# A change to a kernel

A Trainium2 kernel in raw Bass. Each change is traced through the code before it is run; then its result is given, and at the end why.

## The inputs

From the reference program:

~~~python
kernel_name = 'mk_conv_preact_d2_conv_nhwc1024_r4_2fc4df'
~~~

The reference program's inputs, by name, type and shape:

~~~text
x: float32 [4, 16, 16, 256]
L0_conv_w_in: float32 [8, 16]
L0_conv_w_qk: float32 [256, 128]
L0_conv_w_out: float32 [16, 8]
L0_conv_rel_bias: float32 [32, 8]
L1_conv_w_qkv: float32 [768, 256]
L1_conv_w_out: float32 [256, 256]
~~~

## The kernel

This version passes the check below. Parts that the changes do not touch are left out, as marked.

~~~python
import math
from contextlib import ExitStack
import numpy as np
import concourse.bass as bass
from concourse import mybir
F32 = mybir.dt.float32
F32R = mybir.dt.float32r
ALU = mybir.AluOpType
ACT = mybir.ActivationFunctionType
AX = mybir.AxisListType
P = 128
BATCH, HEIGHT, WIDTH, CH = 4, 16, 16, 256
TOK = HEIGHT * WIDTH
TT = TOK // P
CT = CH // P
HD = 16
HA = 8
HB = 16
CHUNK = 4 * WIDTH
NCH = TOK // CHUNK
GRP = 32
GC = CH // GRP
EPS = 1e-5
SCALE = HD ** -0.5
LOWEST = float(np.finfo(np.float32).min)
NBUCKET = 32
MAXDIST = 32
UNITS = 2 * BATCH
BLK = 8
BW = 512
TOEP = CH + P
NDIAG = 512
C_ID, C_GRP, C_SUB, C_HEAD, C_QUAD, C_HALF, C_PAIR, C_LOW = (0, P, 2 * P) + tuple(2 * P + HD + n for n in (0, 8, 12, 14, 18))
C_END = C_LOW + 1
# ... lines 35 to 46 left out
    half, exact = NBUCKET // 2, NBUCKET // 4
# ... lines 48 to 52 left out
def build(nc, x, w_in, w_qk, w_outa, rel_bias, w_qkv, w_outb, consts, buckets, out):
    with ExitStack() as ctx:
        def sb(name, shape, dt=F32):
            return ctx.enter_context(nc.sbuf_tensor(name, shape, dt))
        def sem(name):
            return ctx.enter_context(nc.semaphore(name))
        X = sb("X", [P, BATCH, TT, CH])
# ... lines 60 to 65 left out
        Rs = sb("Rs", [P, BATCH, GRP])
        eps = sb("eps", [P, 1])
        warm = sb("warm", [P, 2])
        avg = sb("avg", [P, P])
        con = sb("con", [P, C_END])
        minus = sb("minus", [P, P], F32R)
        rb = sb("rb", [NBUCKET, HA])
        Km = sb("Km", [P, 2, 4, TOK], F32R)
        Tk = sb("Tk", [P, HA, TOEP])
        Tq = sb("Tq", [P, HA, TOEP])
        win = sb("win", [HA, HEIGHT])
        wouta = sb("wouta", [HEIGHT, HA])
        WinK = sb("WinK", [P, TT, P])
        WoutK = sb("WoutK", [P, TT, P])
        WQh, WQl, WKh, WKl = (sb(n, [P, 2, P], F32R) for n in ("WQh", "WQl", "WKh", "WKl"))
        WTh = sb("WTh", [P, CT, 3 * CH], F32R)
        WTl = sb("WTl", [P, CT, 3 * CH], F32R)
        WoT = sb("WoT", [P, 2, CH])
        XRh = sb("XRh", [P, CH], F32R)
        XRl = sb("XRl", [P, CH], F32R)
        QH = sb("QH", [P, 2, CH], F32R)
        QF = sb("QF", [P, 2, CH])
        KF = sb("KF", [P, 2, CH])
        Qst = sb("Qst", [P, 2, 2, CH], F32R)
        MRING = 11
        QM = sb("QM", [P, MRING, CH], F32R)
        KH = sb("KH", [P, 2, 2, CH], F32R)
        KL = sb("KL", [P, 2, 2, CH], F32R)
        VA = sb("VA", [P, 3, 2, HA, 32])
        XT = sb("XT", [P, CT, TOK])
        XTh = sb("XTh", [P, CT, TOK], F32R)
        XTl = sb("XTl", [P, CT, TOK], F32R)
        bst = sb("bst", [P, CT, 6])
        agg = sb("agg", [P, CT, 2])
        gm = sb("gm", [P, CT])
# ... lines 101 to 106 left out
        KORDER = (0, 0, 1, 2, 3, 2, 1)
        WINDOW = (0, 1, 5, 3)
# ... lines 109 to 111 left out
        QRING = 3
        Qk = sb("Qk", [P, QRING, BW])
        VB = sb("VB", [P, 2, NCH, HB, 32])
        PT = sb("PT", [P, BLK, BW])
# ... lines 116 to 122 left out
        NM = sb("NM", [P, 2, 32])
        DRING = 3
        D = sb("D", [P, DRING, BW], F32R)
        OS = sb("OS", [P, 2, BW])
        RC = sb("RC", [P, 2, 16])
        ON = sb("ON", [P, 2, 2, P])
        OT = sb("OT", [P, 2, 2, P])
        Y = sb("Y", [P, 2, CH])
        bank = [ctx.enter_context(nc.psum_tensor(f"bank{n}", [P, BW], F32)) for n in range(8)]
        S_BANK, Z_BANK, O_BANK, F_BANK, G_BANK = 0, 2, 4, 6, 7
        rows = nc.dram_tensor("bias_rows", (HA, NDIAG), F32, kind="Internal").ap()
# ... lines 134 to 137 left out
        TPARTS = 4
        toep_in = [sem(f"toep_in{n}") for n in range(TPARTS)]
        y_out = [sem(f"y_out{half}") for half in range(2)]
        fills, dve_fills = sem("fills"), sem("dve_fills")
        rounded = sem("rounded")
        spread_ready = sem("spread_ready")
        small_done, small_ready = sem("small_done"), sem("small_ready")
        diag_done, diag_ready = sem("diag_done"), sem("diag_ready")
        wqk_done, wqk_ready = sem("wqk_done"), sem("wqk_ready")
        wb_done, wb_ready, wl_ready = sem("wb_done"), sem("wb_ready"), sem("wl_ready")
        tq_done, tq_ready = sem("tq_done"), sem("tq_ready")
        part_ready, mean_done, mu_ready = sem("part_ready"), sem("mean_done"), sem("mu_ready")
        cent_ready, cent_pool, sq_ready = sem("cent_ready"), sem("cent_pool"), sem("sq_ready")
        part2_ready, var_done, sd_ready, rs_ready = sem("part2_ready"), sem("var_done"), sem("sd_ready"), sem("rs_ready")
        xn_dve, xn_pool = sem("xn_dve"), sem("xn_pool")
        xr_done, xr_ready, xrl_ready = sem("xr_done"), sem("xr_ready"), sem("xrl_ready")
        q_done, k_done, v_done = sem("q_done"), sem("k_done"), sem("v_done")
        qh_ready, kh_ready, q_ready, k_ready, v_ready = (sem(n) for n in ("qh_ready", "kh_ready", "q_ready", "k_ready", "v_ready"))
        vx_ready = sem("vx_ready")
        xt_done, gm_done, gv_done, xt_ready, xf_ready, xl_ready = (sem(n) for n in ("xt_done", "gm_done", "gv_done", "xt_ready", "xf_ready", "xl_ready"))
        agg_ready, mom_ready, gve_ready, grs_ready, gnb_ready = (sem(n) for n in ("agg_ready", "mom_ready", "gve_ready", "grs_ready", "gnb_ready"))
        stat_step = sem("stat_step")
        s_done, max_ready, da_ready, d_ready = (sem(n) for n in ("s_done", "max_ready", "da_ready", "d_ready"))
        km_ready, qk_ready = sem("km_ready"), sem("qk_ready")
        zb_ready, qm_ready = sem("zb_ready"), sem("qm_ready")
        z_done, p_ready, pv_done, os_ready = sem("z_done"), sem("p_ready"), sem("pv_done"), sem("os_ready")
        t1_done, rc_ready, on_ready, t2_done, ot_ready, f_done = (sem(n) for n in ("t1_done", "rc_ready", "on_ready", "t2_done", "ot_ready", "f_done"))
        res_ready = sem("res_ready")
        block = ctx.enter_context(nc.Block())
        def is_a(i):
            return i < BATCH
        def halves(i):
            return i + 1 if is_a(i) else BATCH + 2 * (i - BATCH + 1)
        def grouped(t, b):
            return t[:, b].rearrange("p t (g c) -> p t g c", c=GC)
        def spread(t, b):
            return t[:, b].unsqueeze(1).unsqueeze(3).to_broadcast([P, TT, GRP, GC])
        def v_total(i):
            return i + 1 if is_a(i) else BATCH + 2 * (i - BATCH + 1)
        LAG = 4
        STEPS = UNITS * BLK + 12
        IN_A, IN_B = range(BATCH), range(BATCH, UNITS)
        XR_A, Q_A, K_A, V_A = -8, -6, -4, -2
        XT_B, GM_B, GV_B, Q_B, K_B, V_B = -9, -8, -7, -4, -3, -2
        FINISH = [(range(UNITS - 1), (10, 13), (12, 15), (13, 16), (15, 18)),
                  (range(UNITS - 1, UNITS), (10, 13), (12, 15), (13, 16), (14, 17))]
        def units_a(units):
            return [i for i in units if i in IN_A]
        def units_b(units):
            return [i for i in units if i in IN_B]
        def due(t, when, units):
            i, rest = divmod(t - when, BLK)
            return [i] if rest == 0 and i in units else []
        AHEAD = 2
        GROUPS = [(0, 1), (1, 2), (2, BATCH)]
        SUM_BANK = [O_BANK + 1, O_BANK, O_BANK + 1]
        @block.sync
        def _(sp):
# ... lines 196 to 198 left out
            for b in range(1, BATCH):
                sp.dma_start(X[:, b], x[b].rearrange("(t p) c -> p t c", p=P)).then_inc(x_in[b], 16)
            sp.wait_ge(diag_ready, 1)
            sp.dma_start(rows, diag).then_inc(rows_out, 16)
            sp.wait_ge(rows_out, 16)
            for n in range(TPARTS):
                h0, h1 = n * HA // TPARTS, (n + 1) * HA // TPARTS
                sp.dma_start(Tk[:, h0:h1, :], bass.AP(rows.tensor, h0 * NDIAG, [[1, P], [NDIAG, h1 - h0], [1, TOEP]])).then_inc(toep_in[n], 16)
            sp.dma_start(wqkv, w_qkv.rearrange("(a p) c -> p a c", p=P)).then_inc(wqkv_in, 16)
            sp.dma_start(woutb, w_outb.rearrange("(a p) c -> p a c", p=P)).then_inc(woutb_in, 16)
# ... lines 209 to 216 left out
        def _(pool):
            pool.wait_ge(win_in, 16)
            nc.gpsimd.tensor_copy(wins, win[:].unsqueeze(2).to_broadcast([HA, HEIGHT, WIDTH])).then_inc(spread_ready, 1)
            pool.wait_ge(wouta_in, 16)
            nc.gpsimd.tensor_copy(woutas, wouta[:].unsqueeze(2).to_broadcast([HEIGHT, HA, HD])).then_inc(spread_ready, 1)
            nc.gpsimd.memset(VA[:, :, :, :, HD:], 1.0).then_inc(fills, 1)
            nc.gpsimd.memset(mhalf[:], -0.5).then_inc(fills, 1)
            for n in range(2):
                pool.wait_ge(fills, 2 + 3 * n)
                nc.gpsimd.memset(VB[:, n, 1:, :, HD:], 1.0).then_inc(fills, 1)
                pool.wait_ge(fills, 3 + 3 * n)
                nc.gpsimd.memset(VB[0:CHUNK, n, 0, :, HD:], 1.0).then_inc(fills, 1)
                pool.wait_ge(fills, 4 + 3 * n)
                nc.gpsimd.memset(VB[CHUNK:, n, 0], 0.0).then_inc(fills, 1)
            pool.wait_ge(fills, 8)
            def center(g):
                pool.wait_ge(mu_ready, g)
                for b in range(*GROUPS[g]):
                    nc.gpsimd.tensor_tensor(grouped(Xc, b), grouped(X, b), spread(Mu, b), op=ALU.subtract).then_inc(cent_pool, 1)
            def scale(g, b):
                pool.wait_ge(rs_ready, g + 1)
                nc.gpsimd.tensor_tensor(grouped(Xn, b)[:, :, ::-1, ::-1], grouped(Xc, b), spread(Rs, b), op=ALU.mult).then_inc(xn_pool, 1)
            def diagonal(i, u):
                idx = i * BLK + u
                pool.wait_ge(max_ready, idx + 1)
                if idx >= DRING:
                    pool.wait_ge(z_done, idx - DRING + 1)
                nc.gpsimd.tensor_tensor(D[:, idx % DRING, 0:CH].rearrange("p (h q) -> p h q", h=2),
                                        con[:, C_ID:C_ID + P].unsqueeze(1).to_broadcast([P, 2, P]),
                                        NM[:, i % 2, 2 * u:2 * u + 2].unsqueeze(2).to_broadcast([P, 2, P]), op=ALU.mult).then_inc(da_ready, 1)
            def high_and_low(i):
                pool.wait_ge(qh_ready, i + 1)
                if i >= 2:
                    pool.wait_ge(qm_ready, BLK * (i - 1))
                nc.gpsimd.tensor_tensor(Qst[:, i % 2], QF[:], QH[:].bitcast(F32), op=ALU.add).then_inc(q_ready, 1)
            def low_keys(i):
                pool.wait_ge(kh_ready, i + 1)
                nc.gpsimd.tensor_tensor(KL[:, i % 2], KF[:], KH[:, i % 2].bitcast(F32), op=ALU.subtract).then_inc(k_ready, 1)
            def head_queries(i, u):
                b, idx = i - BATCH, (i - BATCH) * BLK + u
                c, g = u // 2, u % 2
                if u == 0:
                    pool.wait_ge(qh_ready, i + 1)
                if idx >= QRING:
                    pool.wait_ge(z_done, i * BLK + u - QRING + 1)
                nc.gpsimd.tensor_tensor(
                    Qk[:, idx % QRING, :].rearrange("p (a v q) -> p v a q", a=4, v=2),
                    Qn[:, b % 2, g, c * CHUNK:(c + 1) * CHUNK].unsqueeze(1).unsqueeze(1).to_broadcast([P, 2, 4, CHUNK]),
                    con[:, C_HEAD:C_HEAD + 8].rearrange("p (v a) -> p v a", v=2).unsqueeze(3).to_broadcast([P, 2, 4, CHUNK]),
                    op=ALU.mult).then_inc(qk_ready, 1)
            def scale_b(b):
                if b:
                    pool.wait_ge(xf_ready, b)
                pool.wait_ge(gve_ready, b + 1)
                nc.gpsimd.tensor_tensor(grs[:], gve[:], mhalf[:], op=ALU.pow).then_inc(grs_ready, 1)
            def window_values(b, ahead):
                n = b % 2
                pool.wait_ge(v_ready, v_total(BATCH + b))
                pool.wait_ge(grs_ready, b + 1)
                if ahead < BATCH * BLK:
                    pool.wait_ge(da_ready, ahead + 1)
                else:
                    pool.wait_ge(qk_ready, ahead - BATCH * BLK + 1)
                nc.gpsimd.tensor_copy(VB[0:CHUNK, n, 0, :, 0:HD], VB[0:CHUNK, n, 1, :, 0:HD]).then_inc(vx_ready, 1)
                pool.wait_ge(vx_ready, 3 * b + 1)
                nc.gpsimd.tensor_copy(VB[0:CHUNK, n, 2, :, 0:HD], VB[0:CHUNK, n, 3, :, 0:HD]).then_inc(vx_ready, 1)
                pool.wait_ge(vx_ready, 3 * b + 2)
                nc.gpsimd.tensor_copy(VB[CHUNK:, n, 2, :, 0:HD], VB[CHUNK:, n, 1, :, 0:HD]).then_inc(vx_ready, 1)
                pool.wait_ge(vx_ready, 3 * b + 3)
            center(1)
            center(2)
# ... lines 288 to 305 left out
        def _(pe):
            ident = con[:, C_ID:C_ID + P]
            def small_weights():
                pe.wait_ge(con_in, 16)
                pe.wait_ge(spread_ready, 2)
                small = bank[Z_BANK]
                for t in range(TT):
                    lhs = wins[:, t * 8:(t + 1) * 8, :].rearrange("h c f -> h (c f)")
                    nc.tensor.matmul(small[:, t * HA:(t + 1) * HA], lhs, con[0:HA, C_ID:C_ID + HA], start=True, stop=True)
                lhs = woutas.rearrange("c h f -> c (h f)")
                nc.tensor.matmul(small[:, 64:64 + HEIGHT], lhs, con[0:HEIGHT, C_ID:C_ID + HEIGHT], start=True, stop=True).then_inc(small_done, 1)
            def bias_rows():
                pe.wait_ge(rb_in, 16)
                pe.wait_ge(hot_in, 16)
                nc.tensor.matmul(bank[Z_BANK + 1][0:HA, :], rb[:], hot, start=True, stop=True).then_inc(diag_done, 1)
            def query_key_weights():
                pe.wait_ge(con_in, 16)
                pe.wait_ge(wqk_in, 16)
                for a in range(2):
                    last = nc.tensor.transpose(bank[S_BANK][:, a * P:(a + 1) * P], wqk[:, a, :], ident)
                last.then_inc(wqk_done, 1)
            def query_bias(h):
                if h == 0:
                    pe.wait_ge(small_ready, 2)
                    pe.wait_ge(diag_ready, 1)
                pe.wait_ge(toep_in[h * TPARTS // HA], 16)
                if h >= 2:
                    pe.wait_ge(tq_ready, h - 1)
                for w in range(3):
                    last = nc.tensor.transpose(bank[Z_BANK + h % 2][:, w * P:(w + 1) * P], Tk[:, h, w * P:(w + 1) * P], ident)
                last.then_inc(tq_done, 1)
            def moments(g, which, ready, done):
                b0, b1 = GROUPS[g]
                pe.wait_ge(ready, g + 1)
                if g == 2:
                    pe.wait_ge(rs_ready, 1)
                col = 256 * which
                for t in range(TT):
                    last = nc.tensor.matmul(bank[SUM_BANK[g]][:, col:col + (b1 - b0) * GRP], avg[:],
                                            Part[:, which, b0:b1, t, :], start=(t == 0), stop=(t == TT - 1))
                last.then_inc(done, 1)
            def wait_bank_f(i):
                if i > 0:
                    if is_a(i - 1):
                        pe.wait_ge(k_ready if i == 1 else kh_ready, i)
                    else:
                        pe.wait_ge(kh_ready, i)
            def project_a(i, step):
                f = bank[G_BANK if step % 2 else F_BANK]
                if step == 0:
                    if i == 0:
                        pe.wait_ge(xn_dve, 1)
                        pe.wait_ge(small_ready, 2)
                    else:
                        pe.wait_ge(xn_pool, i)
                    wait_bank_f(i)
                    for t in range(TT):
                        last = nc.tensor.matmul(f[:, 0:CH], WinK[:, t, :], Xn[:, i, t, :], start=(t == 0), stop=(t == TT - 1))
                    last.then_inc(xr_done, 1)
                if step == 1:
                    if i == 0:
                        pe.wait_ge(wqk_ready, 4)
                    else:
                        pe.wait_ge(v_ready, v_total(i - 1))
                    pe.wait_ge(xr_ready, i + 1)
                    for n, (w, v) in enumerate(((WQh, XRh), (WQl, XRh), (WQh, XRl))):
                        if v is XRl:
                            pe.wait_ge(xrl_ready, i + 1)
                        for t in range(2):
                            last = nc.tensor.matmul(f[:, t * CH:(t + 1) * CH], w[:, t, :], v[:, ::-1],
                                                    start=(n + t == 0), stop=(n == 2), skip_group_check=True)
                    last.then_inc(q_done, 1)
                if step == 2:
                    for n, (w, v) in enumerate(((WKh, XRh), (WKl, XRh), (WKh, XRl))):
                        for t in range(2):
                            last = nc.tensor.matmul(f[:, t * CH:(t + 1) * CH], w[:, t, :], v[:],
                                                    start=(n + t == 0), stop=(n == 2), skip_group_check=True)
                    last.then_inc(k_done, 1)
                if step == 3:
                    pe.wait_ge(qh_ready if i else q_ready, i + 1)
                    for m in range(2):
                        for t in range(TT):
                            last = nc.tensor.matmul(f[:, m * P:(m + 1) * P], Xn[:, i, t, m * P:(m + 1) * P], WinK[:, t, :],
                                                    start=(t == 0), stop=(t == TT - 1))
                    last.then_inc(v_done, 1)
            def project_b(i, step):
# ... lines 392 to 401 left out
                if step == 1:
                    pe.wait_ge(agg_ready, b + 1)
                    pe.wait_ge(v_ready, v_total(i - 1))
                    nc.tensor.matmul(m[:, 0:CT], con[:, C_GRP:C_GRP + P], agg[:, :, 0], start=True, stop=True).then_inc(gm_done, 1)
                if step == 2:
                    pe.wait_ge(mom_ready, b + 1)
                    nc.tensor.matmul(m[:, 4:4 + CT], con[:, C_GRP:C_GRP + P], mom[:], start=True, stop=True).then_inc(gv_done, 1)
                if step in (3, 4):
                    if step == 3:
# ... lines 411 to 416 left out
                    for n, (w, v) in enumerate(((WTh, XTh), (WTl, XTh), (WTh, XTl))):
                        if step == 3 and v is XTl:
                            pe.wait_ge(xl_ready, b + 1)
                        for g in range(2):
                            for k in range(CT):
                                col = (step - 3) * CH + g * P
                                last = nc.tensor.matmul(f[:, g * TOK:(g + 1) * TOK], w[:, k, col:col + P], v[:, k, :],
                                                        start=(n + g + k == 0), stop=(n == 2 and k == CT - 1), skip_group_check=True)
                    last.then_inc(q_done if step == 3 else k_done, 1)
                if step == 5:
                    f = m
                    pe.wait_ge(qh_ready, i + 1)
                    for n, (w, v) in enumerate(((WTh, XTh), (WTl, XTh), (WTh, XTl))):
                        for t in range(TT):
                            for k in range(CT):
                                last = nc.tensor.matmul(f[:, t * CH:(t + 1) * CH], v[:, k, t * P:(t + 1) * P], w[:, k, 2 * CH:],
                                                        start=(n + t + k == 0), stop=(n == 2 and k == CT - 1), skip_group_check=True)
                    last.then_inc(v_done, 1)
            def scores_a(i, u):
                s = bank[S_BANK + u % 2]
                queries = QM[:, (i * BLK + u) % MRING, :]
                pe.wait_ge(qm_ready, i * BLK + u + 1)
                for nt in range(2):
                    last = nc.tensor.matmul(s[:, nt * CH:(nt + 1) * CH], queries[:, nt * P:(nt + 1) * P], KH[:, i % 2, u // 4, :], start=(nt == 0), stop=(nt == 1), skip_group_check=True)
                return last
            def scores_b(i, u):
                b = i - BATCH
                c, g = u // 2, u % 2
                if u < 2:
                    pe.wait_ge(km_ready, 2 * b + g + 1)
                keys = Km[:, g, :, :]
                if c == 0:
                    rhs = keys[:, :, 0:CHUNK].unsqueeze(2).to_broadcast([P, 4, 2, CHUNK])
                else:
                    rhs = keys[:, :, (c - 1) * CHUNK:(c + 1) * CHUNK]
                return nc.tensor.matmul(bank[S_BANK + u % 2][:], Qs[:, b % 2, g, c].rearrange("p v q -> p (v q)"), rhs,
                                        start=True, stop=True)
            def shifted_a(i, u):
                z = bank[Z_BANK + u % 2]
                n, q = i % 2, u // 4
                zs = z[:].rearrange("p (s n) -> p s n", s=2)
                nc.tensor.matmul(z[:], minus[:], D[:, (i * BLK + u) % DRING, 0:CH].unsqueeze(1).to_broadcast([P, 2, CH]),
                                 start=True, stop=False, skip_group_check=True)
                for s in range(2):
                    for keys in (KH, KL):
                        last = nc.tensor.matmul(zs[:, s, :], keys[:, n, q, s * P:(s + 1) * P], QM[:, (i * BLK + u) % MRING, :],
                                                start=False, stop=(s == 1 and keys is KL), skip_group_check=True)
                return last
            def shifted_b(i, u):
                z = bank[Z_BANK + u % 2]
                b = i - BATCH
                c, g = u // 2, u % 2
                nc.tensor.matmul(z[:], minus[:], D[:, (i * BLK + u) % DRING, :], start=True, stop=False, skip_group_check=True)
                pe.wait_ge(qk_ready, b * BLK + u + 1)
                w = WINDOW[c] * CHUNK
                return nc.tensor.matmul(z[:], Kf[:, b % 3, g, w:w + 2 * CHUNK], Qk[:, (b * BLK + u) % QRING, :],
                                        start=False, stop=True, skip_group_check=True)
            def scores(i, u):
                idx = i * BLK + u
                if u == 0:
                    pe.wait_ge(q_ready, i + 1)
                    if is_a(i):
                        pe.wait_ge(kh_ready, i + 1)
                if idx >= 2:
                    pe.wait_ge(max_ready, idx - 1)
                (scores_a if is_a(i) else scores_b)(i, u).then_inc(s_done, 1)
            def shifted(i, u):
                idx = i * BLK + u
                if is_a(i):
                    pe.wait_ge(da_ready, idx + 1)
                else:
                    pe.wait_ge(d_ready, idx - BATCH * BLK + 1)
                if u == 0:
                    pe.wait_ge(k_ready if is_a(i) else kh_ready, i + 1)
                if idx >= 2:
                    pe.wait_ge(p_ready, idx - 1)
                (shifted_a if is_a(i) else shifted_b)(i, u).then_inc(z_done, 1)
            def values(i, half):
                o = bank[O_BANK + half]
# ... lines 496 to 560 left out
            def weights_b(n):
                if n == 0:
                    pe.wait_ge(wqkv_in, 16)
                    pe.wait_ge(rs_ready, 2)
                else:
                    pe.wait_ge(wl_ready, n)
                if n == 3:
                    pe.wait_ge(woutb_in, 16)
                for m in range(4):
                    if n < 3:
                        src = wqkv[:, 2 * n + m % 2, (m // 2) * P:(m // 2 + 1) * P]
                    else:
                        src = woutb[:, m % 2, (m // 2) * P:(m // 2 + 1) * P]
                    last = nc.tensor.transpose(bank[O_BANK][:, m * P:(m + 1) * P], src, ident)
                last.then_inc(wb_done, 1)
            pe.wait_ge(dve_fills, 1)
            moments(0, 0, part_ready, mean_done)
            bias_rows()
            query_key_weights()
            moments(0, 1, part2_ready, var_done)
            small_weights()
            moments(1, 0, part_ready, mean_done)
            project_a(0, 0)
            moments(2, 0, part_ready, mean_done)
            project_a(0, 1)
            project_a(0, 2)
            query_bias(0)
            query_bias(1)
            moments(1, 1, part2_ready, var_done)
            pe.wait_ge(rounded, 1)
            for t in range(STEPS):
                if t < UNITS * BLK:
                    scores(t // BLK, t % BLK)
                if 0 <= t - LAG < UNITS * BLK:
                    shifted((t - LAG) // BLK, (t - LAG) % BLK)
                if t < 3:
                    query_bias(2 * t + 2)
                    query_bias(2 * t + 3)
                if t == 0:
                    project_a(0, 3)
                if t == 1:
                    moments(2, 1, part2_ready, var_done)
                if t in (4, 5, 7, 9):
                    weights_b((4, 5, 7, 9).index(t))
                for step, when in enumerate((XR_A, Q_A, K_A, V_A)):
                    for i in due(t, when, IN_A[1:]):
                        project_a(i, step)
# ... lines 608 to 622 left out
        def _(dve):
            V = nc.vector
            V.memset(avg[:], 1.0 / (TOK * GC)).then_inc(dve_fills, 1)
            V.memset(eps[:], EPS).then_inc(dve_fills, 1)
            def part_sums(g, src, which, done):
                b0, b1 = GROUPS[g]
                V.tensor_reduce(Part[:, which, b0:b1].rearrange("p b t g -> p (b t g)"),
                                src[:, b0:b1].rearrange("p b t (g c) -> p (b t g) c", c=GC), AX.X, ALU.add).then_inc(done, 1)
# ... lines 631 to 653 left out
            def small_weights():
                dve.wait_ge(con_in, 16)
                dve.wait_ge(small_done, 1)
                sub = con[:, C_SUB:C_SUB + HD]
                small = bank[Z_BANK]
                V.tensor_tensor(WinK[:].rearrange("p t (h f) -> p (t h) f", f=HD),
                                small[:, 0:TT * HA].unsqueeze(2).to_broadcast([P, TT * HA, HD]),
                                sub.unsqueeze(1).to_broadcast([P, TT * HA, HD]), op=ALU.mult).then_inc(small_ready, 1)
                V.tensor_tensor(WoutK[:].rearrange("p t (c f) -> p (t c) f", f=WIDTH),
                                small[:, 64:64 + HEIGHT].unsqueeze(2).to_broadcast([P, HEIGHT, WIDTH]),
                                sub.unsqueeze(1).to_broadcast([P, HEIGHT, WIDTH]), op=ALU.mult).then_inc(small_ready, 1)
            def query_key_weights():
                dve.wait_ge(wqk_done, 1)
                for k, (high, low) in enumerate(((WQh, WQl), (WKh, WKl))):
                    src = bank[S_BANK][:, 0:2 * P].rearrange("p (h k d) -> p h k d", k=2, d=HD)[:, :, k, :]
                    src = src.unsqueeze(2).to_broadcast([P, HA, 2, HD])
                    high, low = (w[:].rearrange("p t (h r d) -> p (t h) r d", r=2, d=HD) for w in (high, low))
                    V.tensor_copy(high, src).then_inc(wqk_ready, 1)
                    dve.wait_ge(wqk_ready, 2 * k + 1)
                    V.tensor_tensor(low, src, high.bitcast(F32), op=ALU.subtract).then_inc(wqk_ready, 1)
            def low_xr(i):
                dve.wait_ge(xr_ready, i + 1)
                if i:
                    dve.wait_ge(k_done, i)
                V.tensor_tensor(XRl[:], bank[F_BANK][:, 0:CH], XRh[:].bitcast(F32), op=ALU.subtract).then_inc(xrl_ready, 1)
            def queries_keys(i, which):
                if is_a(i):
                    f = bank[G_BANK if which == 0 else F_BANK]
                    if which == 0:
                        dve.wait_ge(qh_ready, i + 1)
                        V.tensor_tensor(Qst[:, i % 2].rearrange("p t n -> p (t n)"), f[:],
                                        QH[:].rearrange("p t n -> p (t n)").bitcast(F32), op=ALU.add).then_inc(q_ready, 1)
                    else:
                        dve.wait_ge(kh_ready, i + 1)
                        V.tensor_tensor(KL[:, i % 2].rearrange("p t n -> p (t n)"), f[:],
                                        KH[:, i % 2].rearrange("p t n -> p (t n)").bitcast(F32), op=ALU.subtract).then_inc(k_ready, 1)
                else:
                    b = i - BATCH
                    if which == 0:
# ... lines 693 to 695 left out
                        for v in range(2):
                            last = V.tensor_scalar(Qs[:, b % 2, :, :, v, :], Qn[:, b % 2].rearrange("p g (c q) -> p g c q", c=NCH),
                                                   con[:, C_HALF + v:C_HALF + v + 1], None, ALU.mult)
                        last.then_inc(q_ready, 1)
            def low_weights(n):
                dve.wait_ge(wb_ready, n + 1)
                src = bank[O_BANK][:].rearrange("p (k r) -> p k r", k=2)
                V.tensor_tensor(WTl[:, :, n * CH:(n + 1) * CH], src, WTh[:, :, n * CH:(n + 1) * CH].bitcast(F32),
                                op=ALU.subtract).then_inc(wl_ready, 1)
            def low_x(b):
                dve.wait_ge(xf_ready, b + 1)
                if b:
                    dve.wait_ge(v_done, BATCH + b)
                V.tensor_tensor(XTl[:], XT[:], XTh[:].bitcast(F32), op=ALU.subtract).then_inc(xl_ready, 1)
# ... lines 710 to 754 left out
            def block_max(i, u):
                dve.wait_ge(s_done, i * BLK + u + 1)
                s = bank[S_BANK + u % 2]
                if i >= 2 and is_a(i - 2):
                    dve.wait_ge(da_ready, (i - 2) * BLK + u + 1)
                elif i >= 2:
                    dve.wait_ge(d_ready, (i - 2 - BATCH) * BLK + u + 1)
                if is_a(i):
                    if i == 0:
                        dve.wait_ge(tq_ready, u + 1)
                    for nt in range(2):
                        half = s[:, nt * CH:(nt + 1) * CH]
                        last = V.tensor_tensor_reduce(half, half, Tq[:, u, nt * P:nt * P + CH],
                                                      1.0, LOWEST, ALU.add, ALU.max, NM[:, i % 2, 2 * u + nt:2 * u + nt + 1])
                    last.then_inc(max_ready, 1)
                else:
                    V.tensor_reduce(NM[:, i % 2, 4 * u:4 * u + 4], s[:].rearrange("p (h m) -> p h m", h=4), AX.X, ALU.max).then_inc(max_ready, 1)
            def diagonal(i, u):
                idx = i * BLK + u
                n = 4
                dve.wait_ge(max_ready, idx + 1)
                dve.wait_ge(z_done, idx - DRING + 1)
                V.tensor_tensor(D[:, idx % DRING, 0:n * P].rearrange("p (h q) -> p h q", h=n),
                                con[:, C_ID:C_ID + P].unsqueeze(1).to_broadcast([P, n, P]),
                                NM[:, i % 2, n * u:n * u + n].unsqueeze(2).to_broadcast([P, n, P]), op=ALU.mult).then_inc(d_ready, 1)
            def biased(i, u):
                z = bank[Z_BANK + u % 2][:].rearrange("p (s n) -> p s n", s=2)
                dve.wait_ge(z_done, i * BLK + u + 1)
                strip = Tk[:, u, :]
                strip = bass.AP(strip.tensor, strip.offset, [strip.ap[0], [P, 2], [1, CH]])
                V.tensor_tensor(z, z, strip, op=ALU.add).then_inc(zb_ready, 1)
            def divide(i, half):
                n = (halves(i - 1) if i else 0) + (0 if is_a(i) else half)
# ... lines 788 to 800 left out
            def residual(i, half):
                n = (halves(i - 1) if i else 0) + (0 if is_a(i) else half)
                o = bank[O_BANK + 1] if is_a(i) else bank[O_BANK + half]
                dve.wait_ge(f_done, n + 1)
                if is_a(i):
                    V.tensor_tensor(X1[:, i].rearrange("p t c -> p (t c)"), o[:], X[:, i].rearrange("p t c -> p (t c)"),
                                    op=ALU.add).then_inc(res_ready, 1)
                else:
                    b = i - BATCH
                    if b:
                        dve.wait_ge(y_out[half], 16 * b)
                    V.tensor_tensor(Y[:, half], o[:, 0:CH], X1[:, b, half, :], op=ALU.add).then_inc(res_ready, 1)
            norm_x(0, 0)
            norm_x(0, 1)
            dve.wait_ge(diag_done, 1)
            V.tensor_copy(diag, bank[Z_BANK + 1][0:HA, :]).then_inc(diag_ready, 1)
            norm_x(0, 2)
            norm_x(1, 0)
# ... lines 819 to 822 left out
            norm_x(2, 0)
            V.tensor_scalar(minus[:], con[:, C_ID:C_ID + P], 0.0, -1.0, ALU.mult, ALU.add).then_inc(rounded, 1)
            low_xr(0)
            norm_x(2, 1)
# ... lines 827 to 867 left out
        def _(act):
            A = nc.scalar
            act.dma_start(con[:], consts).then_inc(con_in, 16)
            act.dma_start(win[:], w_in).then_inc(win_in, 16)
            act.dma_start(wouta[:], w_outa).then_inc(wouta_in, 16)
# ... lines 873 to 875 left out
            def squares(b):
                if b == 0:
                    act.wait_ge(cent_ready, 1)
                else:
                    act.wait_ge(cent_pool, b)
                A.activation(Sq[:, b], Xc[:, b], ACT.Square).then_inc(sq_ready, 1)
            def deviation(g):
                b0, b1 = GROUPS[g]
                act.wait_ge(var_done, g + 1)
                A.activation(Sd[:, b0:b1].rearrange("p b g -> p (b g)"), bank[SUM_BANK[g]][:, 256:256 + (b1 - b0) * GRP],
                             ACT.Sqrt, bias=eps[:]).then_inc(sd_ready, 1)
            def weights_b(n):
                act.wait_ge(wb_done, n + 1)
                src = bank[O_BANK][:].rearrange("p (k r) -> p k r", k=2)
                dst = WTh[:, :, n * CH:(n + 1) * CH] if n < 3 else WoT[:]
                A.activation(dst, src, ACT.Copy).then_inc(wb_ready, 1)
            def projected(i, which):
                f = bank[G_BANK if which == 1 else F_BANK]
                if is_a(i):
                    if which == 0:
                        act.wait_ge(xr_done, i + 1)
                        if i:
                            act.wait_ge(k_done, i)
                        A.activation(XRh[:], f[:, 0:CH], ACT.Copy).then_inc(xr_ready, 1)
                    if which == 1:
                        act.wait_ge(q_done, i + 1)
                        if i:
                            act.wait_ge(q_ready, i)
                        last = A.activation(QH[:].rearrange("p t n -> p (t n)"), f[:], ACT.Copy, scale=con[:, C_LOW:C_LOW + 1])
                        if i:
                            last = A.activation(QF[:].rearrange("p t n -> p (t n)"), f[:], ACT.Copy)
                        last.then_inc(qh_ready, 1)
                    if which == 2:
                        act.wait_ge(k_done, i + 1)
                        if i >= 2:
                            act.wait_ge(z_done, BLK * (i - 1))
                            act.wait_ge(k_ready, i)
                        last = A.activation(KH[:, i % 2].rearrange("p t n -> p (t n)"), f[:], ACT.Copy)
                        if i:
                            last = A.activation(KF[:].rearrange("p t n -> p (t n)"), f[:], ACT.Copy)
                        last.then_inc(kh_ready, 1)
                else:
                    b = i - BATCH
                    if which == 0:
                        act.wait_ge(gnb_ready, b + 1)
                        if b:
                            act.wait_ge(v_done, i)
                        for dst, ready in ((XTh, xt_ready), (XT, xf_ready)):
                            for k in range(CT):
                                last = A.activation(dst[:, k, :], f[:, k * TOK:(k + 1) * TOK], ACT.Identity,
                                                    bias=gnb[:, k:k + 1], scale=grs[:, k:k + 1])
                            last.then_inc(ready, 1)
                    if which == 1:
                        act.wait_ge(q_done, i + 1)
                        if b >= 2:
                            act.wait_ge(qk_ready, BLK * (b - 1))
                        A.activation(Qn[:, b % 2].rearrange("p g n -> p (g n)"), f[:], ACT.Copy).then_inc(qh_ready, 1)
                    if which == 2:
                        act.wait_ge(k_done, i + 1)
                        if b >= 3:
                            act.wait_ge(z_done, BLK * (i - 2))
                        src = f[:].rearrange("p (g n) -> p g n", g=2)
                        for slot, c, m in ((0, 0, 1), (1, 0, 4), (5, 2, 1), (6, 1, 1)):
                            last = A.activation(Kf[:, b % 3, :, slot * CHUNK:(slot + m) * CHUNK],
                                                src[:, :, c * CHUNK:(c + m) * CHUNK], ACT.Copy)
                        last.then_inc(kh_ready, 1)
            def head_queries(i, u):
                idx = i * BLK + u
                if u == 0:
                    act.wait_ge(q_ready, i + 1)
                if idx >= MRING:
                    act.wait_ge(z_done, idx - MRING + 1)
                A.activation(QM[:, idx % MRING, :], Qst[:, i % 2, u // 4, :].bitcast(F32), ACT.Copy,
                             scale=con[:, C_PAIR + u % 4:C_PAIR + u % 4 + 1]).then_inc(qm_ready, 1)
            def head_keys(i, g):
                b = i - BATCH
                act.wait_ge(kh_ready, i + 1)
                if b:
                    act.wait_ge(s_done, BLK * (i - 1) + 7 + g)
                for a in range(4):
                    last = A.activation(Km[:, g, a, :], Kf[:, b % 3, g, CHUNK:CHUNK + TOK], ACT.Copy,
                                        scale=con[:, C_QUAD + a:C_QUAD + a + 1])
                last.then_inc(km_ready, 1)
            def probabilities(i, u):
                if is_a(i):
                    act.wait_ge(zb_ready, i * BLK + u + 1)
                else:
                    act.wait_ge(z_done, i * BLK + u + 1)
                if i >= 1 and u % 4 == 0:
                    act.wait_ge(pv_done, 2 * (i - 1) + u // 4 + 1)
                A.activation(PT[:, u, :], bank[Z_BANK + u % 2][:], ACT.Exp, scale=SCALE).then_inc(p_ready, 1)
            def unnormalised(i, half):
                act.wait_ge(pv_done, 2 * i + half + 1)
                if i:
                    act.wait_ge(t1_done, halves(i - 1) - (0 if is_a(i - 1) else 1 - half))
                w = CH if is_a(i) else BW
                A.activation(OS[:, half, 0:w], bank[O_BANK + half][:, 0:w], ACT.Copy).then_inc(os_ready, 1)
            def normalised(i, half):
                n = (halves(i - 1) if i else 0) + (0 if is_a(i) else half)
                t2 = bank[O_BANK + half]
                act.wait_ge(t2_done, n + 1)
                if i:
                    act.wait_ge(f_done, halves(i - 1) - (0 if is_a(i - 1) else 1 - half))
                A.activation(OT[:, 0 if is_a(i) else half].rearrange("p a b -> p (a b)"), t2[:, 0:2 * P], ACT.Copy).then_inc(ot_ready, 1)
            def query_bias(h):
                act.wait_ge(tq_done, h + 1)
                A.activation(Tq[:, h, :], bank[Z_BANK + h % 2][:, 0:TOEP], ACT.Copy).then_inc(tq_ready, 1)
            squares(0)
            deviation(0)
            projected(0, 0)
            squares(1)
            projected(0, 1)
            projected(0, 2)
            query_bias(0)
            head_queries(0, 0)
            query_bias(1)
            head_queries(0, 1)
            deviation(1)
            squares(2)
            squares(3)
            for t in range(STEPS):
                if t < 3:
                    query_bias(2 * t + 2)
                    query_bias(2 * t + 3)
                if t == 1:
                    deviation(2)
                    A.activation(warm[:, 1:2], eps[:], ACT.Exp)
                if t in (4, 5, 7, 9):
                    weights_b((4, 5, 7, 9).index(t))
                if 0 <= t - LAG < UNITS * BLK:
                    probabilities((t - LAG) // BLK, (t - LAG) % BLK)
                ahead = t + AHEAD
                if ahead < BATCH * BLK:
                    head_queries(ahead // BLK, ahead % BLK)
                for step, when in enumerate((XR_A, Q_A, K_A)):
                    for i in due(t, when, IN_A[1:]):
                        projected(i, step)
                for step, when in enumerate((GV_B + 1, Q_B, K_B)):
                    for i in due(t, when, IN_B):
                        projected(i, step)
                for units, pv, t1, t2, out_step in FINISH:
                    for half in range(2):
                        for i in due(t, t2[half], units_b(units)):
# ... lines 1019 to 1027 left out
def kernel(x, L0_conv_w_in, L0_conv_w_qk, L0_conv_w_out, L0_conv_rel_bias, L1_conv_w_qkv, L1_conv_w_out):
# ... lines 1029 to 1038 left out
    aps = {name: nc.dram_tensor(name, a.shape, mybir.dt.from_np(a.dtype), kind="ExternalInput").ap() for name, a in arrays.items()}
    out = nc.dram_tensor("y", (BATCH, TOK, CH), F32, kind="ExternalOutput").ap()
# ... lines 1041 to 1044 left out
~~~

## The check

Each version is built for the chip and then run in the instruction-level simulator with its race detector on. The run must end, and the outputs must be finite and agree with the reference within bounds. A version can fail by a data race, a semaphore race, a deadlock, NaN or inf, wrong values, a read of memory that it has not written, or a refusal by the build. The simulator fills memory that was never written with NaN and refuses most reads of bytes that still belong to an earlier tile.

## Change 1, to the kernel above

~~~diff
--- before.py
+++ after.py
@@ -87,8 +87,7 @@
         QF = sb("QF", [P, 2, CH])
         KF = sb("KF", [P, 2, CH])
         Qst = sb("Qst", [P, 2, 2, CH], F32R)
-        MRING = 11
-        QM = sb("QM", [P, MRING, CH], F32R)
+        HR = 2 * HD
         KH = sb("KH", [P, 2, 2, CH], F32R)
         KL = sb("KL", [P, 2, 2, CH], F32R)
         VA = sb("VA", [P, 3, 2, HA, 32])
@@ -159,7 +158,7 @@
         stat_step = sem("stat_step")
         s_done, max_ready, da_ready, d_ready = (sem(n) for n in ("s_done", "max_ready", "da_ready", "d_ready"))
         km_ready, qk_ready = sem("km_ready"), sem("qk_ready")
-        zb_ready, qm_ready = sem("zb_ready"), sem("qm_ready")
+        zb_ready = sem("zb_ready")
         z_done, p_ready, pv_done, os_ready = sem("z_done"), sem("p_ready"), sem("pv_done"), sem("os_ready")
         t1_done, rc_ready, on_ready, t2_done, ot_ready, f_done = (sem(n) for n in ("t1_done", "rc_ready", "on_ready", "t2_done", "ot_ready", "f_done"))
         res_ready = sem("res_ready")
@@ -247,7 +246,7 @@
             def high_and_low(i):
                 pool.wait_ge(qh_ready, i + 1)
                 if i >= 2:
-                    pool.wait_ge(qm_ready, BLK * (i - 1))
+                    pool.wait_ge(z_done, BLK * (i - 1))
                 nc.gpsimd.tensor_tensor(Qst[:, i % 2], QF[:], QH[:].bitcast(F32), op=ALU.add).then_inc(q_ready, 1)
             def low_keys(i):
                 pool.wait_ge(kh_ready, i + 1)
@@ -434,10 +433,10 @@
                     last.then_inc(v_done, 1)
             def scores_a(i, u):
                 s = bank[S_BANK + u % 2]
-                queries = QM[:, (i * BLK + u) % MRING, :]
-                pe.wait_ge(qm_ready, i * BLK + u + 1)
+                r0 = u % 4 * HR
+                queries = Qst[r0:r0 + HR, i % 2, u // 4, :]
                 for nt in range(2):
-                    last = nc.tensor.matmul(s[:, nt * CH:(nt + 1) * CH], queries[:, nt * P:(nt + 1) * P], KH[:, i % 2, u // 4, :], start=(nt == 0), stop=(nt == 1), skip_group_check=True)
+                    last = nc.tensor.matmul(s[:, nt * CH:(nt + 1) * CH], queries[:, nt * P:(nt + 1) * P], KH[r0:r0 + HR, i % 2, u // 4, :], start=(nt == 0), stop=(nt == 1), skip_group_check=True)
                 return last
             def scores_b(i, u):
                 b = i - BATCH
@@ -453,13 +452,13 @@
                                         start=True, stop=True)
             def shifted_a(i, u):
                 z = bank[Z_BANK + u % 2]
-                n, q = i % 2, u // 4
+                n, q, r0 = i % 2, u // 4, u % 4 * HR
                 zs = z[:].rearrange("p (s n) -> p s n", s=2)
                 nc.tensor.matmul(z[:], minus[:], D[:, (i * BLK + u) % DRING, 0:CH].unsqueeze(1).to_broadcast([P, 2, CH]),
                                  start=True, stop=False, skip_group_check=True)
                 for s in range(2):
                     for keys in (KH, KL):
-                        last = nc.tensor.matmul(zs[:, s, :], keys[:, n, q, s * P:(s + 1) * P], QM[:, (i * BLK + u) % MRING, :],
+                        last = nc.tensor.matmul(zs[:, s, :], keys[r0:r0 + HR, n, q, s * P:(s + 1) * P], Qst[r0:r0 + HR, n, q, :],
                                                 start=False, stop=(s == 1 and keys is KL), skip_group_check=True)
                 return last
             def shifted_b(i, u):
@@ -939,14 +938,6 @@
                             last = A.activation(Kf[:, b % 3, :, slot * CHUNK:(slot + m) * CHUNK],
                                                 src[:, :, c * CHUNK:(c + m) * CHUNK], ACT.Copy)
                         last.then_inc(kh_ready, 1)
-            def head_queries(i, u):
-                idx = i * BLK + u
-                if u == 0:
-                    act.wait_ge(q_ready, i + 1)
-                if idx >= MRING:
-                    act.wait_ge(z_done, idx - MRING + 1)
-                A.activation(QM[:, idx % MRING, :], Qst[:, i % 2, u // 4, :].bitcast(F32), ACT.Copy,
-                             scale=con[:, C_PAIR + u % 4:C_PAIR + u % 4 + 1]).then_inc(qm_ready, 1)
             def head_keys(i, g):
                 b = i - BATCH
                 act.wait_ge(kh_ready, i + 1)
@@ -987,9 +978,7 @@
             projected(0, 1)
             projected(0, 2)
             query_bias(0)
-            head_queries(0, 0)
             query_bias(1)
-            head_queries(0, 1)
             deviation(1)
             squares(2)
             squares(3)
@@ -1004,9 +993,6 @@
                     weights_b((4, 5, 7, 9).index(t))
                 if 0 <= t - LAG < UNITS * BLK:
                     probabilities((t - LAG) // BLK, (t - LAG) % BLK)
-                ahead = t + AHEAD
-                if ahead < BATCH * BLK:
-                    head_queries(ahead // BLK, ahead % BLK)
                 for step, when in enumerate((XR_A, Q_A, K_A)):
                     for i in due(t, when, IN_A[1:]):
                         projected(i, step)
~~~

### Trace

1. The diff, hunk by hunk.
 - SBUF: `MRING` and `QM` [128, 11, 256] go; `HR = 32` is added.
 - Semaphores: `qm_ready` goes.
 - Pool `high_and_low`: for i >= 2 the wait becomes `z_done >= 8(i-1)`.
 - PE `scores_a`: operands become `Qst[r0:r0+32, ...]` and `KH[r0:r0+32, ...]`, and the wait `qm_ready >= idx+1` goes. It writes banks 0 and 1.
 - PE `shifted_a`: KH, KL and Qst are cut to 32 rows. It writes banks 2 and 3.
 - ACT: `head_queries` goes, with its waits on `q_ready` and `z_done`, its two early calls and its call in the loop.

2. Do 32 rows hold the head? The weights are laid out `p t (h r d)` with r=2 and d=16, so head u occupies rows 32(u%4) to 32(u%4)+31 of tile u//4. For u=0, r0=0 and t=0. For u=5, r0=32 and t=1. For u=7, r0=96 and t=1. `C_PAIR` has four columns (14 to 17). Its values are in left-out lines, but a 0/1 mask over those rows is the only use that fits `u % 4`. The dropped rows contributed zero products, so the sums agree.

3. Operand legality. Row starts are 0, 32, 64 and 96, the same in both operands, as the Trainium skill's TensorE page requires for row tiles. The F32R pairs are unchanged. SBUF use shrinks. Both names are written in full over 128 partitions: Qst by DVE for i=0 and by Pool after that, KH by ACT.

4. Can two row tiles hit one bank at once? The Trainium skill's PSUM page warns about different row tiles of one tiling mode in one bank. In `shifted_a` all four short matmuls of one u share r0, and the leading `minus` matmul spans the full array. Heads u and u+2 share a bank with different r0, but `scores` waits `max_ready >= idx-1` and `shifted` waits `p_ready >= idx-1`. For idx=2 these mean head 0 was consumed, hence finished. Closed for idx >= 2.

5. Is Qst written before PE reads it? `scores(i, 0)` waits `q_ready >= i+1` directly, and `shifted(i, 0)` comes later on PE. With i=0 the DVE write increments q_ready to 1. Closed by `pe.wait_ge(q_ready, i + 1)`.

6. Is Qst overwritten too early? Unit 2 writes slot 0, last read by `shifted(0, 7)`, whose z_done is 8; the wait for i=2 is 8. Unit 3 waits 16, which covers unit 1. The scores of that unit precede on PE, and matmuls complete in program order. For unit 1 slot 1 is fresh. Closed.

7. Can that new wait deadlock? `project_a(2, 1)` runs on PE at t=12 and `shifted(0, 7)` at t=11. Pool first waits `qh_ready >= 3`, which needs q_done 3, issued after z_done 8 in PE order. The z_done wait is already met by then, and for i=3 in the same way (t=20 against 19). No cycle.

8. Other buffers guarded by ACT's removed waits: KH in `projected(i, 2)` keeps `z_done >= 8(i-1)` and `k_ready >= i`; QH and QF keep `q_ready >= i`. These stand alone.

9. What else did `pe.wait_ge(qm_ready, idx+1)` order? ACT is strict FIFO. At t=2 ACT issued `query_bias(6)`, `query_bias(7)`, then `head_queries(0, 4)`, making qm_ready 5. PE's `scores(0, 4)` at t=4 waited for qm_ready 5. So both ACT copies out of `bank[Z_BANK + h % 2]` were known finished before PE went on to `shifted(0, 0)` at t=4. That edge has gone.

10. Does another line keep that edge? Buffer by buffer:
 - PE at t=2: `query_bias(6)` transposes into bank 2 after `tq_ready >= 5`; `query_bias(7)` transposes into bank 3 after `tq_ready >= 6`. PE never waits for tq_ready 7 or 8.
 - ACT: `A.activation(Tq[:, h, :], bank[Z_BANK + h % 2][:, 0:TOEP], ACT.Copy)` reads bank 2 for h=6, columns 0 to 383, and makes tq_ready 7.
 - PE at t=4: `scores(0, 4)` waits `max_ready >= 3`. On DVE `block_max(0, 2)` needs tq_ready 3 only.
 - PE then runs `shifted(0, 0)`: da_ready 1 (from max_ready 1) and k_ready 1, and no p_ready wait because `if idx >= 2` is false. It writes all of bank 2 with `start=True`.

11. Could project calls between t=2 and t=4 supply it? `project_a(1, 0)` is at t=0. `project_a(1, 1)` is at t=4, after `shifted`, and waits xr_ready 2 from ACT's t=0. `weights_b(0)` at t=4 also follows `shifted` and waits rs_ready 2. `moments(2, 1)` at t=1 waits part2_ready and rs_ready 1. None reaches ACT's t=2. The `FINISH` work starts at t=10 or later. The left-out DVE and Pool loops are partly unseen; the printed waits leading to max_ready 3, da_ready 1 and k_ready 1 show no dependence on tq_ready 7.

12. Second instance: `shifted(0, 1)` at t=5 writes bank 3, last read by ACT for h=7 (tq_ready 8). `scores(0, 5)` waits max_ready 4, meaning tq_ready 4 only; `project_a(1, 1)` adds xr and xrl from earlier. Also open. From idx=2, p_ready 1 follows ACT's t=2 in FIFO order, so later heads are covered.

13. Middle and last trips: `shifted(3, 7)` has idx 31 and waits p_ready 30. Its bank was last read by ACT for idx 29, which is covered. The B units never used QM. No further gap there.

14. Weighing: values, Qst reuse, row starts and progress all close. The gap is PE's write of bank 2 against ACT's read for `query_bias(6)`, and the same for bank 3 with h=7. The removed qm_ready wait had ordered them through ACT's FIFO, and no printed wait replaces it. A race detector that follows orderings should report this PSUM pair at the first shifted scores, whatever the timing. The residual doubt is an unseen DVE or Pool wait. Forecast: data race.

Verdict before the run: it fails with a data race (chance of passing: 12 in 100).

### Result

The version failed with a data race.

~~~text
PsumBankConflict: PSUM bank conflict (core 0): PE WRITE(bank2) and the earlier Activation READ(bank2) both use PSUM bank 2, partitions 0-31, and nothing orders them: the earlier instruction is Activation instruction #24 and engine PE is only synchronized with Activation instructions through #22.
Prior Instruction I-2490 : ACT Activation wait:S[tq_done]>=7 out=[dt.float32@Tq_set+2304:[[3072, 128], [1, 384]]] in=[dt.float32@bank2_set:[[512, 128], [1, 384]], 0, 1, 0] func=ActivationFunctionType.Copy  update:S[tq_ready]++1
Current Instruction I-466 :  PE Matmult wait:S[k_ready]>=1 out=[dt.float32@bank2_set:[[512, 128], [1, 512]]] in=[dt.float32r@D_set:[[1536, 128], [0, 2], [1, 256]], dt.float32r@minus_set:[[128, 128], [1, 128]]] start_tensor_calc=True stop_tensor_calc=False tile_size=(128, 128) tile_position=(0, 0) 
~~~

## Trying a fix

Step 10 found this fault: Activation I-2490, waiting for `tq_done` 7, is head 6's bank 2 read; PE I-466, waiting for `k_ready` 1, is the `minus` matmul of `shifted(0, 0)`. Step 12's bank 3 twin needs `tq_ready` 8. The repair must restore both edges.

~~~diff
--- before.py
+++ after.py
@@ -490,4 +490,6 @@
                 if idx >= 2:
                     pe.wait_ge(p_ready, idx - 1)
+                else:
+                    pe.wait_ge(tq_ready, HA - 1 + idx)
                 (shifted_a if is_a(i) else shifted_b)(i, u).then_inc(z_done, 1)
             def values(i, half):
~~~

The new waits ask `tq_ready` for 7 before bank 2 and 8 before bank 3. Each count includes the read concerned, and only ACT raises it, in order. ACT reaches both copies from PE transposes at t=2, before `shifted` starts at t=4, so no cycle arises. Later heads keep `p_ready`. The remaining risk is another edge that `qm_ready` gave to left-out lines, or a simulator objection to the 32-row tiles that this race hid. A pass is likely. Chance of passing: 83 in 100.

The patched version passed the check.

The run confirms that the two edges are enough for the check; the patched version was not run on a chip. The patch cures the fault by placing both bias copies before the writes of their banks. The 32-row operands and the removal of `QM` stay. The bank 3 wait was not tested alone, and the printed code shows no further place to mend.

## Why change 1 failed

The deciding rule, from the message and the Trainium skill's PSUM page, is that two engines on one bank and quadrant must be ordered. Before the change, `pe.wait_ge(qm_ready, i * BLK + u + 1)` protected these lines through ACT's in-order queue.

On a chip (not run), an overlap raises `PSUM_COLLISION` and can corrupt the read, and a late copy takes scores for bias. Harm depends on ACT lagging.

The trace in hindsight. The forecast was right. Steps 9 and 10 decided it: they found the lost edge and named the pair that the message reports. Two steps misdate calls: `due` fires when t = 8i + when, and `Q_A` is -6. In step 11 `project_a(1, 1)` is therefore at t=2, before `shifted(0, 0)`, not at t=4; `project_a(1, 2)` is the call at t=4. Step 11's conclusion stands, since `project_a(1, 1)` waits on `v_ready` 1, `xr_ready` 2 and `xrl_ready` 2, and none of them reaches ACT's t=2. In step 7 `project_a(2, 1)` is at t=10, before `shifted(0, 7)` at t=11, and for i=3 it is t=18 against 19. So `q_done` 3 comes before `z_done` 8, and the new wait in `high_and_low` is not already met by PE order. Step 7's reason for there being no deadlock is false, and a sound one needs the order of Pool's calls, which is left out; the patched version, which keeps that wait, ran to its end in the simulator.

Step 12's second pair, bank 3 with h=7, is not named by the message; it is likely open by the same waits, and the patched version orders it too, so no run shows it alone. The result settles step 11's doubt for the first pair: no left-out DVE or Pool wait orders it. Step 2 rested partly on unprinted `C_PAIR` values. The patched version keeps the 32-row operands, and its pass supports that step's claim that the sums agree, in the simulator.

To carry over. Look especially at first trips where a guard such as `if idx >= 2` is off.
